# A change to a kernel

A Trainium2 kernel in raw Bass. Each change is traced through the code before it is run; then its result is given, and at the end why.

## The inputs

From the reference program:

~~~python
kernel_name = 'mk_flamingo_gated_d1_seqx_r4_59e8da'
~~~

The reference program's inputs, by name, type and shape:

~~~text
x: float32 [4, 512, 512]
fside_BxS2xS2_0: float32 [4, 512, 512]
ctx_1024: float32 [4, 512, 256]
g_xattn: float32 [1]
g_ffn: float32 [1]
L0_ffn_gate_w: float32 [16, 512]
L0_ffn_w_gate: float32 [16, 512, 352]
L0_ffn_w_up: float32 [16, 512, 352]
L0_ffn_w_down: float32 [16, 352, 512]
L0_ffn_ws_gate: float32 [512, 704]
L0_ffn_ws_up: float32 [512, 704]
L0_ffn_ws_down: float32 [704, 512]
~~~

## The kernel

This version passes the check below. Parts that the changes do not touch are left out, as marked.

~~~python
from contextlib import ExitStack
import concourse.bass as bass
from concourse import mybir
ALU = mybir.AluOpType
ACT = mybir.ActivationFunctionType
AX = mybir.AxisListType
F32 = mybir.dt.float32
R32 = mybir.dt.float32r
BF16 = mybir.dt.bfloat16
U32 = mybir.dt.uint32
P = 128
BANK = 512
# ... lines 13 to 17 left out
def flamingo_block(nc, x, guw, dw, g_x, g_f, gate_w, w_gate, w_up, w_down, s_gate, s_up, s_down, out):
    B, T, D = x.shape
    I2 = dw.shape[2]
    E, _, I = w_gate.shape
    IS = s_gate.shape[1]
    CAP = 256
    HALF = CAP // P
    J = T // P
# ... lines 26 to 31 stand in the diff
    SREST = IS - MFULL * P
    MS = MFULL + 1
    GU = 2 * IS
    assert T == BANK and D == BANK and 2 * SREST == P and 2 * I2 == D and HALF == 2 and M == 3 and E % 2 == 0
    x_v = x.rearrange("b (p j) d -> b p j d", j=J)
# ... lines 37 to 47 left out
    base = -(-nc.sbuf_base // 32) * 32
    def place(cursor, name, shape, dt=F32):
        n = 2 if dt == BF16 else 4
        for k in shape[1:]:
            n *= k
        at = cursor[0]
        cursor[0] += -(-n // 32) * 32
        return nc.alloc_sbuf_tensor_at(name, shape, dt, offset=at)
    cur = [base]
    x2 = place(cur, "x2", [P, B, J, D])
    ident = place(cur, "ident", [P, P])
    ident_b = place(cur, "ident_b", [P, P], BF16)
    ones = place(cur, "ones", [P, P])
# ... lines 61 to 67 stand in the diff
    tg = place(cur, "tg", [P, 2])
    lg = place(cur, "lg", [P, NT, E])
    gate_hi = place(cur, "gate_hi", [P, C, E], R32)
    gate_lo = place(cur, "gate_lo", [P, C, E], R32)
    wts = place(cur, "wts", [P, 2, NT])
    slots = place(cur, "slots", [P, 2, NT], U32)
    slot_col = place(cur, "slot_col", [P, 2, J, 2], U32)
    idx = place(cur, "idx", [P, HALF, E], U32)
    idx_col = place(cur, "idx_col", [P, 2, HALF], U32)
    region = cur[0]
    w1 = place(cur, "w1", [P, J, D])
    xn = place(cur, "xn", [P, J, D])
    xr = place(cur, "xr", [P, J, D], BF16)
    wr = place(cur, "wr", [P, J, D], BF16)
    q_x = place(cur, "q_x", [P, C, T], BF16)
    q_w = place(cur, "q_w", [P, C, D], BF16)
    diag_a = place(cur, "diag_a", [P, D])
    row_s_a = place(cur, "row_s_a", [P, D])
    row_w_a = place(cur, "row_w_a", [P, D])
# ... lines 87 to 90 left out
    ar = place(cur, "ar", [P, J, I2], BF16)
    wr2 = place(cur, "wr2", [P, J, I2], BF16)
# ... lines 93 to 96 left out
    row_w_b = place(cur, "row_w_b", [P, D])
# ... lines 98 to 116 left out
    cur = [route]
    r_key = place(cur, "r_key", [P, NT, E])
    r_exp = place(cur, "r_exp", [P, NT, E])
    r_oh = [place(cur, f"r_oh{k}", [P, NT, E]) for k in range(2)]
# ... lines 121 to 130 stand in the diff
    raw_gu[0] = place(cur, "raw_gu0", [P, 2, C, I])
    raw_d[0] = place(cur, "raw_d0", [P, M, D])
    w_hi[0] = place(cur, "w_hi0", [P, 2, C, I], R32)
    w_lo[0] = place(cur, "w_lo0", [P, 2, C, I], R32)
    xg[0] = place(cur, "xg0", [P, HALF, D])
    assert cur[0] <= route
    cur = [route]
# ... lines 138 to 141 left out
    cur = [shared]
# ... lines 143 to 151 left out
    cur = [sd_at]
    ex_xhi[1] = place(cur, "ex_xhi1", [P, C, CAP], R32)
    ex_xlo[1] = place(cur, "ex_xlo1", [P, C, CAP], R32)
    for q in range(2):
        eo[q] = place(cur, f"eo{q}", [P, HALF, D])
    ex_hhi = place(cur, "ex_hhi", [P, M, CAP], R32)
    ex_hlo = place(cur, "ex_hlo", [P, M, CAP], R32)
    ex_silu = place(cur, "ex_silu", [P, 2, CAP])
# ... lines 160 to 166 stand in the diff
    with ExitStack() as ctx:
        def sem(name):
            return ctx.enter_context(nc.semaphore(name))
        ps_a = ctx.enter_context(nc.psum_tensor("ps_a", [P, 2, BANK], F32))
        ps_gu = ctx.enter_context(nc.psum_tensor("ps_gu", [P, 2, BANK], F32))
        ps_d = ctx.enter_context(nc.psum_tensor("ps_d", [P, 4, BANK], F32))
        ps_xt = ps_a[:, :, :].rearrange("p u (c n) -> p (u c) n", n=CAP)
        x_in, w1_in, w2_in, gates_in, router_in = (sem(n) for n in ("x_in", "w1_in", "w2_in", "gates_in", "router_in"))
        sgu_in, sd_in = sem("sgu_in"), sem("sd_in")
        x2n_out = sem("x2n_out")
        const_ready, masks_ready, tanh_done = sem("const_ready"), sem("masks_ready"), sem("tanh_done")
        router_t, router_hi, router_lo = sem("router_t"), sem("router_hi"), sem("router_lo")
        sgu_hi, sgu_lo, sdn_hi, sdn_lo = sem("sgu_hi"), sem("sgu_lo"), sem("sdn_hi"), sem("sdn_lo")
        full, free = [sem("full_a"), sem("full_b")], [sem("free_a"), sem("free_b")]
        chain, var_done, rstd_done, ratio_done, root_done, pm_done = (
            [sem(f"{n}_{layer}") for layer in "ab"]
            for n in ("chain", "var_done", "rstd_done", "ratio_done", "root_done", "pm_done"))
        smooth_diag, step_diag, ws_done, x_steps, w_steps, x_scaled, w_scaled, qx_done, qw_done = (
            [sem(f"{n}_{layer}") for layer in "ab"]
            for n in ("smooth_diag", "step_diag", "ws_done", "x_steps", "w_steps", "x_scaled", "w_scaled",
                      "qx_done", "qw_done"))
        xn_done, pmx_done, silu_done, gated_done = sem("xn_done"), sem("pmx_done"), sem("silu_done"), sem("gated_done")
        x2n_done, xt_hi_done, logits_staged = sem("x2n_done"), sem("xt_hi_done"), sem("logits_staged")
        sh_gu, sh_sg, sh_h, sh_hi, sh_lo, sh_ring, sh_sum = (
            sem(n) for n in ("sh_gu", "sh_sg", "sh_h", "sh_hi", "sh_lo", "sh_ring", "sh_sum"))
        rt_key = sem("rt_key")
        rt, r_exp_done, seq_done, rank_done = sem("rt"), sem("r_exp_done"), sem("seq_done"), sem("rank_done")
        pos_done, table_mm, idx_ready, routed = (
            sem("pos_done"), sem("table_mm"), sem("idx_ready"), sem("routed"))
        raw_in = [sem("raw_in0"), sem("raw_in1")]
        xg_in = [sem("xg_in0"), sem("xg_in1")]
        eo_out = [sem("eo_out0"), sem("eo_out1")]
        col_done, ex_xt, ex_xh, ex_x = sem("col_done"), sem("ex_xt"), sem("ex_xh"), sem("ex_x")
        ex_whi, ex_wlo, ex_wdhi, ex_wdlo = sem("ex_whi"), sem("ex_wlo"), sem("ex_wdhi"), sem("ex_wdlo")
        ex_gu, ex_sg, ex_h, ex_hi, ex_lo, ex_d, ex_eo = (
            sem(n) for n in ("ex_gu", "ex_sg", "ex_h", "ex_hi", "ex_lo", "ex_d", "ex_eo"))
        cols_staged = sem("cols_staged")
        slot_cols, got_in, sum_half, summed, out_done = (
            sem("slot_cols"), [sem("got_in0"), sem("got_in1")], sem("sum_half"), sem("summed"), sem("out_done"))
        block = ctx.enter_context(nc.Block())
        LA, LB = 0, 1
# ... lines 208 to 210 left out
        def unit(layer, b, u):
            return COUNT[layer] * b + u + 1
        @block.sync
        def _(sp):
            def load_w1(b):
                sp.dma_start(w1[:], guw_v[b]).then_inc(w1_in, 16)
            def load_w2(b):
                sp.dma_start(w2[:], dw_v[b]).then_inc(w2_in, 16)
            def load_raw(e, q):
                sp.dma_start(raw_gu[q][:, 0], wg_v[e]).then_inc(raw_in[q], 16)
                sp.dma_start(raw_gu[q][:, 1], wu_v[e]).then_inc(raw_in[q], 16)
                sp.dma_start(raw_d[q][:, 0:M - 1, :],
                             w_down[e, 0:(M - 1) * P, :].rearrange("(m p) d -> p m d", p=P)).then_inc(raw_in[q], 16)
                sp.dma_start(raw_d[q][0:ROWS[M - 1], M - 1, :], w_down[e, (M - 1) * P:I, :]).then_inc(raw_in[q], 16)
            def store_x2n(b):
                sp.wait_ge(x2n_done, b + 1)
                sp.dma_start(x2n_v[b], y[:]).then_inc(x2n_out, 16)
            def store_eo(e, q):
                sp.wait_ge(ex_eo, e + 1)
                sp.dma_start(eo_v[e], eo[q][:]).then_inc(eo_out[q], 16)
            sp.dma_start(x2[:, 0], x_v[0]).then_inc(x_in, 16)
            load_w1(0)
            sp.dma_start(y[0:E, 0, :], gate_w).then_inc(router_in, 16)
            sp.dma_start(tg[:, 0:1], g_x.rearrange("(a n) -> a n", a=1).broadcast_to((P, 1))).then_inc(gates_in, 16)
            sp.dma_start(tg[:, 1:2], g_f.rearrange("(a n) -> a n", a=1).broadcast_to((P, 1))).then_inc(gates_in, 16)
            load_w2(0)
            sp.dma_start(x2[:, 1:B], x_v[1:B].rearrange("b p j d -> p b j d")).then_inc(x_in, 16)
            whole, rest = slice(0, MFULL * P), slice(MFULL * P, IS)
            for n, (src, part, at) in enumerate(((sg_v, whole, 0), (su_v, whole, MFULL * P),
                                                 (sg_v, rest, 2 * MFULL * P), (su_v, rest, 2 * MFULL * P + SREST))):
                width = part.stop - part.start
                sp.dma_start(raw_sgu[:, :, at:at + width], src[:, :, part]).then_inc(sgu_in, 16)
            sp.dma_start(raw_sd[:, 0:MFULL, :],
                         s_down[0:MFULL * P, :].rearrange("(m p) d -> p m d", p=P)).then_inc(sd_in, 16)
            sp.dma_start(raw_sd[0:SREST, MFULL, :], s_down[MFULL * P:IS, :]).then_inc(sd_in, 16)
            sp.wait_ge(qw_done[LA], 1)
            load_w1(1)
            with sp.Fori(1, B - 1) as r:
                sp.wait_ge(qw_done[LB], r)
                load_w2(r)
                sp.wait_ge(qw_done[LA], r + 1)
                load_w1(r + 1)
                store_x2n(r - 1)
            sp.wait_ge(qw_done[LB], B - 1)
            load_w2(B - 1)
            store_x2n(B - 2)
            sp.wait_ge(gated_done, B)
            load_raw(0, 0)
            store_x2n(B - 1)
            sp.wait_ge(sh_gu, MS * B)
            load_raw(1, 1)
            def step(e, q):
                sp.wait_ge(ex_whi, e + 1)
                sp.wait_ge(ex_wlo, e + 1)
                sp.wait_ge(ex_wdhi, e + 1)
                sp.wait_ge(ex_wdlo, e + 1)
# ... lines 267 to 276 left out
            sp.wait_ge(eo_out[0], 16 * (E // 2))
            sp.wait_ge(eo_out[1], 16 * (E // 2))
            with sp.Fori(0, B) as b:
                sp.wait_ge(summed, b + 1)
                sp.dma_start(out_v[b], x2[:, b]).then_inc(out_done, 16)
            sp.wait_ge(out_done, 16 * B)
        @block.gpsimd
        def _(pool):
            pool.memset(ident[:], 0.0).then_inc(const_ready, 1)
            pool.memset(ones[:], 1.0).then_inc(const_ready, 1)
            pool.memset(powers[:, 0, :], 0.5).then_inc(const_ready, 1)
            pool.memset(powers[:, 1, :], -0.5).then_inc(const_ready, 1)
            pool.memset(ln_eps[:], LN_EPS).then_inc(const_ready, 1)
            pool.iota(slot_no[:], [[1, CAP]], base=0, channel_multiplier=0,
# ... lines 291 to 299 stand in the diff
                               pattern=[[1, P]], channel_multiplier=-1).then_inc(masks_ready, 1)
            pool.wait_ge(masks_ready, 2)
            pool.tensor_copy(ident_b[:], ident[:]).then_inc(masks_ready, 1)
            def norm_scale(layer, b):
                sm, done = small[layer], rstd_done[layer]
                pool.wait_ge(var_done[layer], b + 1)
                pool.tensor_tensor(sm["var_eps"][:], mv[layer][:, :, 1], ln_eps[:], ALU.add).then_inc(done, 1)
# ... lines 307 to 313 left out
            def smooth_weights(layer, b, w, row, width, u):
                pool.wait_ge(free[layer], unit(layer, b, u))
                pool.tensor_tensor(w[:], w[:], row[:].unsqueeze(1).broadcast_to((P, J, width)),
                                   ALU.mult).then_inc(ws_done[layer], 1)
            def split_shared(c0, c1):
                pool.wait_ge(sgu_hi, 1)
                pool.tensor_tensor(sw_lo[:, c0:c1, :], raw_sgu[:, c0:c1, :], sw_hi[:, c0:c1, :].bitcast(F32),
                                   ALU.subtract).then_inc(sgu_lo, 1)
            def split_shared_down():
# ... lines 323 to 325 left out
                pool.tensor_tensor(sd_lo[0:SREST, MFULL, :], raw_sd[0:SREST, MFULL, :],
                                   sd_hi[0:SREST, MFULL, :].bitcast(F32), ALU.subtract).then_inc(sdn_lo, 1)
# ... lines 328 to 347 left out
            def gather(e, q):
                pool.tensor_copy(idx_col[:, q, :], idx[:, :, e]).then_inc(col_done, 1)
                pool.wait_ge(col_done, e + 1)
                pool.sem_inc(cols_staged, 1)
                for h in range(HALF):
                    pool.indirect_dma_start(xg[q][:, h, :], None, x2n_dram,
                                            bass.IndirectOffsetOnAxis(idx_col[:, q, h:h + 1], 0)).then_inc(xg_in[q], 16)
            def split(e, q):
                pool.wait_ge(ex_whi, e + 1)
                pool.tensor_tensor(w_lo[q][:], raw_gu[q][:], w_hi[q][:].bitcast(F32), ALU.subtract).then_inc(ex_wlo, 1)
            pool.wait_ge(x2n_out, 16 * B)
# ... lines 359 to 366 stand in the diff
                pool.wait_ge(ex_xt, e + 1)
                gather(e + 2, q)
            step(0, 0)
# ... lines 370 to 387 left out
            with pool.Fori(1, B // 2) as r:
                for k in range(2):
                    pool.wait_ge(summed, 2 * r + k - 1)
                    gather_rows(2 * r + k, k)
        @block.scalar
# ... lines 393 to 401 stand in the diff
            def split_shared_down():
                act.wait_ge(sd_in, 32)
                act.activation(sd_hi[:, 0:MFULL, :], raw_sd[:, 0:MFULL, :], ACT.Copy)
                act.activation(sd_hi[0:SREST, MFULL, :], raw_sd[0:SREST, MFULL, :], ACT.Copy).then_inc(sdn_hi, 1)
            def copy_row(layer, b, u, dst, scale=1.0):
                act.wait_ge(full[layer], unit(layer, b, u))
                act.activation(dst[:], bank(layer), ACT.Copy, scale=scale).then_inc(free[layer], 1)
# ... lines 409 to 414 left out
            def rounded(b, src, dst, scaled, done):
                act.wait_ge(scaled, b + 1)
                act.activation(dst[:], src[:], ACT.Copy, bias=-MAGIC).then_inc(done, 1)
            def integers(layer, b, u0, n, dst):
                for u in range(n // 2):
                    act.wait_ge(full[layer], unit(layer, b, u0 + u))
                    act.activation(dst[:, 2 * u:2 * u + 2, :], bank(layer).bitcast(BF16).rearrange("p (c t) -> p c t", c=2),
                                   ACT.Copy).then_inc(free[layer], 1)
            def layer_silu(a):
                act.wait_ge(free[LA], unit(LA, a, A_H + J - 1))
                act.activation(gated[:], xn[:, :, 0:I2], ACT.Silu).then_inc(silu_done, 1)
            def x_hi(b):
                for c in range(C):
                    act.wait_ge(full[LB], unit(LB, b, B_X2T + c))
                    act.activation(xt_hi[:, c, :], bank(LB), ACT.Copy).then_inc(xt_hi_done, 1)
            def logits(b):
                act.wait_ge(full[LB], unit(LB, b, B_LG))
                act.activation(diag_b[0:E, :], bank(LB)[0:E, :], ACT.Copy).then_inc(free[LB], 1)
            def token_logits(b):
                act.wait_ge(full[LB], unit(LB, b, B_LGT))
                act.activation(lg[:].rearrange("p (b j) e -> p b (j e)", j=J)[:, b], bank(LB)[:, 0:J * E],
                               ACT.Copy).then_inc(free[LB], 1)
            def sh(f, m):
                n = MS * f + m
                k = P if m < MFULL else SREST
                act.wait_ge(sh_gu, n + 1)
                if m == MFULL:
                    act.wait_ge(sh_lo, n)
                    act.activation(sh_hid[0:SREST, 1 - m % 2, :], ps_gu[SREST:P, 0, :], ACT.Copy)
                act.activation(sh_hid[0:k, m % 2, :], ps_gu[0:k, 0, :], ACT.Silu).then_inc(sh_sg, 1)
                act.wait_ge(sh_h, n + 1)
                act.wait_ge(sh_ring, n + 1)
                act.activation(sh_hhi[0:k, m % RING, :], sh_hid[0:k, m % 2, :], ACT.Copy).then_inc(sh_hi, 1)
            def iteration(a, b, f):
# ... lines 449 to 459 left out
                if b is not None:
                    quantise(b, w2, small[LB]["w_inv"], wr2, w_steps[LB], w_scaled[LB], qw_done[LB])
                    integers(LB, b, B_QA, C2, q_a)
                    integers(LB, b, B_QW, C2, q_w2)
                sh_chunk(3)
                if b is not None:
                    copy_row(LB, b, B_WSTEP, row_w_b, scale=tg[:, 0:1])
                if a is not None:
                    quantise(a, xn, small[LA]["x_inv"], xr, x_steps[LA], x_scaled[LA], qx_done[LA])
# ... lines 469 to 477 stand in the diff
                if a is not None:
                    layer_silu(a)
                if b is not None:
                    logits(b)
# ... lines 482 to 487 stand in the diff
            with act.Fori(2, B) as r:
                iteration(r, r - 1, r - 2)
            iteration(None, B - 1, B - 2)
            def weights_gu(e, k, q):
                act.wait_ge(raw_in[q], 64 * k + 64)
                act.activation(w_hi[q][:], raw_gu[q][:], ACT.Copy).then_inc(ex_whi, 1)
            def weights_d(e, q):
                act.activation(wd_hi[q][:, 0:M - 1, :], raw_d[q][:, 0:M - 1, :], ACT.Copy)
                act.activation(wd_hi[q][0:ROWS[M - 1], M - 1, :], raw_d[q][0:ROWS[M - 1], M - 1, :],
                               ACT.Copy).then_inc(ex_wdhi, 1)
            def tokens(e, q):
                act.wait_ge(ex_xt, e + 1)
                act.activation(ex_xhi[q][:], ps_xt, ACT.Copy).then_inc(ex_xh, 1)
            def hidden(e, q, m, first):
                n, k = M * e + m, ROWS[m]
                act.wait_ge(ex_gu, n + 1)
                act.activation(ex_silu[0:k, (q + m) % 2, :], ps_gu[0:k, (q + m) % 2, 0:CAP], ACT.Silu).then_inc(ex_sg, 1)
# ... lines 505 to 507 left out
                act.activation(ex_hhi[0:k, m, :], ex_hid[0:k, (q + m) % 2, :], ACT.Copy).then_inc(ex_hi, 1)
            def rows_out(e, k, q):
# ... lines 510 to 512 left out
                act.activation(eo[q][:], ps_d[:, 2 * q:2 * q + 2, :], ACT.Copy).then_inc(ex_eo, 1)
# ... lines 514 to 534 left out
            act.wait_ge(sh_sum, B)
# ... lines 536 to 544 left out
        def _(dve):
            links = [0, 0]
            LINKS = (LINKS_A, LINKS_B)
            def link(ins, layer, b):
# ... lines 549 to 557 stand in the diff
                for j in range(J):
                    last = dve.bn_stats(bn[layer][:, j, :], x2[:, n, j, :])
                link(last, layer, b)
                dve.memset(after_wait[:], 0.0)
# ... lines 562 to 570 left out
            def largest(layer, b, u, dst, width):
                dve.wait_ge(full[layer], unit(layer, b, u))
                dve.tensor_reduce(dst, bank(layer)[:, 0:width * P].rearrange("p (c q) -> p c q", q=P), AX.X,
                                  ALU.max).then_inc(free[layer], 1)
            def ratio(layer, b, u, w_max, x_max):
                sm, width = small[layer], w_max.shape[1]
                w = sm["recip_w"][:, 0:width]
                dve.wait_ge(free[layer], unit(layer, b, u))
                link(dve.tensor_scalar(w, w_max, Q_EPS, None, ALU.max), layer, b)
                link(dve.reciprocal(w, w), layer, b)
                dve.scalar_tensor_tensor(out=sm["ratio"][:, 0:width], in0=x_max, scalar=Q_EPS, in1=w,
                                         op0=ALU.max, op1=ALU.mult).then_inc(ratio_done[layer], 1)
# ... lines 583 to 602 left out
            def first_activations(a):
                dve.wait_ge(full[LA], unit(LA, a, A_RS))
                dve.tensor_tensor(xn[:], xn[:], bank(LA).unsqueeze(1).broadcast_to((P, J, D)),
                                  ALU.mult).then_inc(free[LA], 1)
                dve.wait_ge(free[LA], unit(LA, a, A_RS))
                step_sizes(LA, a, "x", xn, x_steps[LA])
            def second_activations(b):
                dve.wait_ge(free[LB], unit(LB, b, B_S))
# ... lines 611 to 613 left out
            def weight_steps(layer, b, w, diag):
                dve.wait_ge(ws_done[layer], b + 1)
                step_sizes(layer, b, "w", w, w_steps[layer])
                diagonals(layer, diag, "w_step", J).then_inc(step_diag[layer], 1)
            def dequantise(layer, b, u0, j, row, dst):
                dve.wait_ge(full[layer], unit(layer, b, u0 + j))
                dve.scalar_tensor_tensor(out=dst[:, j, :], in0=bank(layer), scalar=small[layer]["x_step"][:, j:j + 1],
                                         in1=row[:], op0=ALU.mult, op1=ALU.mult).then_inc(free[layer], 1)
            def sh(f, m):
                n = MS * f + m
                k = P if m < MFULL else SREST
                dve.wait_ge(sh_sg, n + 1)
                up = ps_gu[:, 1, :] if m < MFULL else sh_hid[0:SREST, 1 - m % 2, :]
                dve.tensor_tensor(sh_hid[0:k, m % 2, :], sh_hid[0:k, m % 2, :], up, ALU.mult).then_inc(sh_h, 1)
                dve.wait_ge(sh_hi, n + 1)
                dve.tensor_tensor(sh_hlo[0:k, m % RING, :], sh_hid[0:k, m % 2, :],
                                  sh_hhi[0:k, m % RING, :].bitcast(F32), ALU.subtract).then_inc(sh_lo, 1)
# ... lines 631 to 636 left out
            def iteration(a, b, f):
                links[:] = [0, 0]
                def sh_chunk(m):
                    if f is not None:
                        sh(f, m)
                if b is not None:
                    dve.wait_ge(w2_in, 16 * b + 16)
                    partial(w2[:], row_w_b[:, 0:I2])
                    dve.wait_ge(gated_done, b + 1)
                    partial(gated[:], row_w_b[:, I2:2 * I2]).then_inc(pm_done[LB], 1)
                if a is not None:
# ... lines 648 to 661 stand in the diff
                if a is not None:
                    dve.wait_ge(xn_done, a + 1)
                    partial(xn[:], diag_a[:]).then_inc(pmx_done, 1)
                    largest(LA, a, A_WT, small[LA]["amax_w"][:], C)
# ... lines 666 to 672 left out
                    weight_steps(LB, b, w2, diag_b)
                if a is not None:
                    smoothing(LA, a, diag_a, row_w_a, C)
                sh_chunk(2)
# ... lines 677 to 695 stand in the diff
                    link(dve.tensor_tensor(x2[:, b], x2[:, b], y[:], ALU.add), LB, b)
                    dve.memset(after_wait[:], 0.0)
                    moments(LB, b, b)
                    normalise(LB, b, y, x2n_done)
                sh_chunk(5)
                for c in range(C):
                    if b is not None:
                        dve.wait_ge(xt_hi_done, C * b + c + 1)
                        dve.tensor_tensor(xt_lo[:, c, :], bank(LB), xt_hi[:, c, :].bitcast(F32),
                                          ALU.subtract).then_inc(free[LB], 1)
                    if a is not None:
                        if c == 0:
                            dve.wait_ge(free[LA], unit(LA, a, A_WSTEP))
                        dequantise(LA, a, A_H, c, row_w_a, xn)
                if a is not None:
                    dve.wait_ge(silu_done, a + 1)
                    dve.tensor_tensor(gated[:], gated[:], xn[:, :, I2:D], ALU.mult).then_inc(gated_done, 1)
                if f is not None:
# ... lines 714 to 719 stand in the diff
            iteration(None, B - 1, B - 2)
            steps = [0]
            def then(ins):
                steps[0] += 1
                ins.then_inc(rt, 1)
                dve.wait_ge(rt, steps[0])
            def per_tile(ap):
                return ap.unsqueeze(2).broadcast_to((P, NT, E))
            last_f = B - 1
            rev = rev_e[:].unsqueeze(1).broadcast_to((P, NT, E))
            T_MAX, T_SUM, T_E, T_W, T_POS = 0, 1, 2, 4, 6
            def top(k):
                return r_top[:, k, :]
            dve.wait_ge(free[LB], unit(LB, B - 1, B_LGT))
# ... lines 734 to 736 left out
            dve.tensor_copy(r_tmp[:], r_key[:]).then_inc(rt_key, 1)
# ... lines 738 to 750 left out
            for b in range(1, B):
                last = dve.tensor_tensor(r_seq[:, 1, b, :], r_seq[:, 1, b - 1, :], r_seq[:, 0, b - 1, :], ALU.add)
                then(last) if b < B - 1 else last.then_inc(seq_done, 1)
# ... lines 754 to 757 left out
            rank = r_rank[:].rearrange("p (b j) e -> p b j e", j=J)
            then(dve.tensor_copy(rank[:, :, 0, :], ps_a[:, 0, 0:B * E].rearrange("p (b e) -> p b e", e=E)))
            for j in range(1, J):
                then(dve.tensor_tensor(rank[:, :, j, :], rank[:, :, j - 1, :], cnt[:, :, j - 1, :], ALU.add))
# ... lines 762 to 782 stand in the diff
                then(dve.scalar_tensor_tensor(out=top(T_POS + k), in0=top(T_E + k), scalar=-float(CAP),
                                              in1=top(T_POS + k), op0=ALU.mult, op1=ALU.add))
                then(dve.tensor_copy(slots[:, k, :], top(T_POS + k)))
            dve.wait_ge(r_exp_done, 1)
            then(dve.tensor_reduce(top(T_SUM), r_exp[:], AX.X, ALU.add))
# ... lines 788 to 796 left out
            def weights_d(e, q):
# ... lines 798 to 801 left out
                dve.tensor_tensor(wd_lo[q][0:k, M - 1, :], raw_d[q][0:k, M - 1, :], wd_hi[q][0:k, M - 1, :].bitcast(F32),
                                  ALU.subtract).then_inc(ex_wdlo, 1)
            def tokens(e, q):
                dve.wait_ge(ex_xh, e + 1)
                dve.tensor_tensor(ex_xlo[q][:], ps_xt, ex_xhi[q][:].bitcast(F32), ALU.subtract).then_inc(ex_x, 1)
            def hidden(e, q, m):
                n, k = M * e + m, ROWS[m]
                dve.wait_ge(ex_sg, n + 1)
                dve.tensor_tensor(ex_hid[0:k, (q + m) % 2, :], ex_silu[0:k, (q + m) % 2, :],
                                  ps_gu[0:k, (q + m) % 2, CAP:2 * CAP], ALU.mult).then_inc(ex_h, 1)
                dve.wait_ge(ex_hi, n + 1)
                dve.tensor_tensor(ex_hlo[0:k, m, :], ex_hid[0:k, (q + m) % 2, :], ex_hhi[0:k, m, :].bitcast(F32),
                                  ALU.subtract).then_inc(ex_lo, 1)
# ... lines 815 to 844 left out
        @block.tensor
        def _(pe):
            def three(dst, a_hi, a_lo, b_hi, b_lo, start, stop):
                pe.matmul(dst, a_hi, b_hi, start=start, stop=False)
# ... lines 849 to 858 stand in the diff
            def turned_maxima(layer, b, u, sem_, src):
                pe.wait_ge(sem_, b + 1)
                empty(layer, b, u)
# ... lines 862 to 871 stand in the diff
                        at = (c % 2 * J + j) * P
                        last = pe.transpose(out16[:, at:at + P], src[:, j, c * P:(c + 1) * P], ident_b[:])
                    if c % 2:
                        last.then_inc(full[layer], 1)
            def row(layer, b, u, sem_, count, diag):
                pe.wait_ge(sem_, count)
                empty(layer, b, u)
                pe.matmul(bank(layer), ones[:], diag[:], start=True, stop=True).then_inc(full[layer], 1)
# ... lines 880 to 884 left out
            def sh_up(f, m, halves=(0, 1)):
                n = MS * f + m
                if halves[0] == 0:
                    if m == 0:
                        pe.wait_ge(free[LB], unit(LB, f, B_X2T + C - 1))
# ... lines 890 to 899 left out
            def sh_down(f, m, tiles=(0, 1, 2, 3)):
                n = MS * f + m
                k = P if m < MFULL else SREST
                if tiles[0] == 0:
                    pe.wait_ge(sh_lo, n + 1)
                for j in tiles:
                    t = slice(j * P, (j + 1) * P)
                    last = three(ps_d[:, j, :], sh_hhi[0:k, m % RING, t], sh_hlo[0:k, m % RING, t],
                                 sd_hi[0:k, m, :], sd_lo[0:k, m, :], m == 0, m == MS - 1)
                if tiles[-1] == J - 1:
                    last.then_inc(sh_ring, 1)
            def iteration(a, b, f):
                def up(*chunk):
                    if f is not None:
                        sh_up(f, *chunk)
                def down(*chunk):
                    if f is not None:
                        sh_down(f, *chunk)
# ... lines 918 to 923 left out
                def turned_tokens(c):
                    if b is not None:
                        empty(LB, b, B_X2T + c)
                        for j in range(J):
                            last = pe.transpose(bank(LB)[:, j * P:(j + 1) * P], y[:, j, c * P:(c + 1) * P], ident[:])
                        last.then_inc(full[LB], 1)
                up(0, (0,))
# ... lines 931 to 939 stand in the diff
                if a is not None:
                    turned_maxima(LA, a, A_XT, pmx_done, diag_a)
                up(2)
                down(1)
                if a is not None:
# ... lines 945 to 954 stand in the diff
                second_product(0)
                up(4, (0,))
                second_product(1)
                up(4, (1,))
# ... lines 959 to 971 stand in the diff
                turned_tokens(0)
                first_product(0)
                down(4, (0, 1))
                turned_tokens(1)
                first_product(1)
# ... lines 977 to 985 stand in the diff
                        pe.wait_ge(router_lo, 1)
                    for c in range(C):
                        last = three(bank(LB)[0:E, :], gate_hi[:, c, :], gate_lo[:, c, :], xt_hi[:, c, :], xt_lo[:, c, :],
                                     c == 0, c == C - 1)
                    last.then_inc(full[LB], 1)
                    empty(LB, b, B_LGT)
                    pe.sem_inc(logits_staged, 1)
                    for j in range(J):
                        last = pe.transpose(bank(LB)[:, j * E:(j + 1) * E], diag_b[0:E, j * P:(j + 1) * P], ident[0:E, 0:E])
# ... lines 995 to 1000 stand in the diff
            pe.wait_ge(sdn_hi, 1)
            pe.wait_ge(sdn_lo, 1)
            with pe.Fori(2, B) as r:
                iteration(r, r - 1, r - 2)
            iteration(None, B - 1, B - 2)
# ... lines 1006 to 1014 left out
            sh_down(f, 1)
            def table(n0, n1):
                for n in range(n0, n1):
# ... lines 1018 to 1036 stand in the diff
                    for h in range(HALF):
                        last = pe.transpose(ps_xt[:, c, h * P:(h + 1) * P], xg[q][:, h, c * P:(c + 1) * P], ident[:])
                last.then_inc(ex_xt, 1)
            def up(e, q, m, first=False):
                n, k = M * e + m, ROWS[m]
                if m == 0:
                    pe.wait_ge(ex_x, e + 1)
                    pe.wait_ge(ex_whi, e + 1)
                    pe.wait_ge(ex_wlo, e + 1)
                if not first or m == 2:
                    pe.wait_ge(ex_h, n - 1)
                u = (q + m) % 2
                for g in range(2):
                    for c in range(C):
                        i = slice(m * P, m * P + k)
                        last = three(ps_gu[0:k, u, g * CAP:(g + 1) * CAP], w_hi[q][:, g, c, i], w_lo[q][:, g, c, i],
                                     ex_xhi[q][:, c, :], ex_xlo[q][:, c, :], c == 0, c == C - 1)
                last.then_inc(ex_gu, 1)
            def down(e, q, m, evicted=True):
                n, k = M * e + m, ROWS[m]
                pe.wait_ge(ex_lo, n + 1)
                if m == 0:
                    pe.wait_ge(ex_wdlo, e + 1)
                    if evicted:
                        pe.wait_ge(ex_eo, e - 1)
                for h in range(HALF):
                    t = slice(h * P, (h + 1) * P)
                    last = three(ps_d[:, 2 * q + h, :], ex_hhi[0:k, m, t], ex_hlo[0:k, m, t],
                                 wd_hi[q][0:k, m, :], wd_lo[q][0:k, m, :], m == 0, m == M - 1)
                last.then_inc(ex_d, 1)
            def step(e, k, q, first=False, last=False, evicted=True):
# ... lines 1068 to 1070 left out
                up(e, q, 1, first)
                down(e, q, 0, evicted)
                if not last:
                    turn_tokens(e + 1, k + q, 1 - q)
                up(e, q, 2, first)
# ... lines 1076 to 1081 stand in the diff
            step(2, 1, 0)
            with pe.Fori(1, E // 2 - 1) as r:
                step(2 * r + 1, r, 1)
                step(2 * r + 2, r + 1, 0)
# ... lines 1086 to 1104 left out
~~~

## The check

Each version is built for the chip and then run in the instruction-level simulator with its race detector on. The run must end, and the outputs must be finite and agree with the reference within bounds. A version can fail by a data race, a semaphore race, a deadlock, NaN or inf, wrong values, a read of memory that it has not written, or a refusal by the build. The simulator fills memory that was never written with NaN and refuses most reads of bytes that still belong to an earlier tile. The race detector takes semaphore waits and drains, with what follows from them, as order. Queue order serves between TensorE's matmuls and transposes, except in the row-tile case below; on another engine it does not order a compute instruction's write after an earlier compute instruction's read, whatever the distance. It also counts as data races, when nothing orders them, two engines on one PSUM bank and 32-partition quadrant, reads included; two matmuls from different row tiles of one tiling mode into one bank and quadrant; and two Pool instructions in which different Q7 cores both read or both write the same 16 partitions, the cores being counted from each operand's start partition. A wait on an engine's compute instruction covers its earlier compute instructions. Most reads of SBUF or PSUM bytes last written under another tensor's name are refused, padding included.

## Change 1, to the kernel above

~~~diff
--- before.py
+++ after.py
@@ -26,6 +26,7 @@
     C = D // P
     C2 = I2 // P
     NT = B * J
+    NPOS = 16
     M = -(-I // P)
     ROWS = [min(P, I - m * P) for m in range(M)]
     MFULL = IS // P
@@ -61,7 +62,7 @@
     before = place(cur, "before", [P, P])
     slot_no = place(cur, "slot_no", [P, CAP])
     rev_e = place(cur, "rev_e", [P, E])
-    tok_no = place(cur, "tok_no", [P, NT])
+    tok_parts = place(cur, "tok_parts", [P, 3, NT])
     powers = place(cur, "powers", [P, 2, J])
     ln_eps = place(cur, "ln_eps", [P, J])
     after_wait = place(cur, "after_wait", [P, 1])
@@ -121,10 +122,10 @@
     r_tmp = place(cur, "r_tmp", [P, NT, E])
     r_cnt = place(cur, "r_cnt", [P, NT, E])
     r_rank = place(cur, "r_rank", [P, NT, E])
-    r_tok = [place(cur, f"r_tok{k}", [P, NT, E]) for k in range(2)]
+    r_tok = [place(cur, f"r_tok{k}", [P, NT, 3, E], BF16) for k in range(2)]
     r_seq = place(cur, "r_seq", [P, 2, B, E])
     r_top = place(cur, "r_top", [P, 12, NT])
-    pos_oh = place(cur, "pos_oh", [P, 4, CAP])
+    pos_oh = place(cur, "pos_oh", [P, NPOS, CAP], BF16)
     assert cur[0] <= shared
     cur = [region]
     raw_gu, raw_d, w_hi, w_lo, wd_hi, wd_lo, ex_xhi, ex_xlo, eo, xg = ([None, None] for _ in range(10))
@@ -160,7 +161,7 @@
     ex_hid = place(cur, "ex_hid", [P, 2, CAP])
     cur = [region]
     got = place(cur, "got", [P, 2, J, 2, D])
-    A_WT, A_XT, A_S, A_RS, A_QX, A_QW, A_WSTEP, A_H, A_UNITS = 0, 1, 2, 3, 4, 6, 8, 9, 13
+    A_WT, A_XT, A_S, A_RS, A_WSTEP, A_QX, A_QW, A_H, A_UNITS = 0, 1, 2, 3, 4, 5, 7, 9, 13
     B_T, B_S, B_QA, B_QW, B_WSTEP, B_Y, B_X2T, B_LG, B_LGT, B_UNITS = 0, 1, 2, 3, 4, 5, 9, 13, 14, 15
     LINKS_A, LINKS_B = 9, 11
     RING = 3
@@ -291,9 +292,10 @@
                       allow_small_or_imprecise_dtypes=True).then_inc(const_ready, 1)
             pool.iota(rev_e[:], [[-1, E]], base=E, channel_multiplier=0,
                       allow_small_or_imprecise_dtypes=True).then_inc(const_ready, 1)
-            pool.iota(tok_no[:], [[T, B], [1, J]], base=0, channel_multiplier=J,
-                      allow_small_or_imprecise_dtypes=True).then_inc(const_ready, 1)
-            pool.wait_ge(const_ready, 8)
+            for n, (pattern, by_p) in enumerate((([[0, B], [0, J]], J), ([[0, B], [1, J]], 0), ([[T, B], [0, J]], 0))):
+                pool.iota(tok_parts[:, n, :], pattern, base=0, channel_multiplier=by_p,
+                          allow_small_or_imprecise_dtypes=True).then_inc(const_ready, 1)
+            pool.wait_ge(const_ready, 10)
             pool.affine_select(out=ident[:], in_=ident[:], compare_op=ALU.not_equal, fill=1.0, base=0,
                                pattern=[[-1, P]], channel_multiplier=1).then_inc(masks_ready, 1)
             pool.affine_select(out=before[:], in_=ones[:], compare_op=ALU.is_gt, fill=0.0, base=0,
@@ -359,8 +361,8 @@
             pool.wait_ge(free[LB], unit(LB, B - 1, B_LGT))
             split(0, 0)
             pool.wait_ge(idx_ready, 1)
+            gather(0, 0)
             pool.wait_ge(routed, 1)
-            gather(0, 0)
             gather(1, 1)
             def step(e, q):
                 split(e + 1, 1 - q)
@@ -393,9 +395,6 @@
         def _(act):
             act.wait_ge(gates_in, 32)
             act.activation(tg[:], tg[:], ACT.Tanh).then_inc(tanh_done, 1)
-            act.wait_ge(router_t, 1)
-            act.activation(gate_hi[:], ps_gu[:, 0, 0:C * E].rearrange("p (c e) -> p c e", c=C),
-                           ACT.Copy).then_inc(router_hi, 1)
             def split_shared():
                 act.wait_ge(sgu_in, 64)
                 act.activation(sw_hi[:], raw_sgu[:], ACT.Copy).then_inc(sgu_hi, 1)
@@ -469,9 +468,9 @@
                     rounded(a, w1, wr, w_scaled[LA], qw_done[LA])
                 sh_chunk(4)
                 if a is not None:
+                    copy_row(LA, a, A_WSTEP, row_w_a)
                     integers(LA, a, A_QX, C, q_x)
                     integers(LA, a, A_QW, C, q_w)
-                    copy_row(LA, a, A_WSTEP, row_w_a)
                 sh_chunk(5)
                 if b is not None:
                     x_hi(b)
@@ -482,6 +481,9 @@
                     token_logits(b)
             act.wait_ge(tanh_done, 1)
             iteration(0, None, None)
+            act.wait_ge(router_t, 1)
+            act.activation(gate_hi[:], ps_gu[:, 0, 0:C * E].rearrange("p (c e) -> p c e", c=C),
+                           ACT.Copy).then_inc(router_hi, 1)
             split_shared()
             iteration(1, 0, None)
             split_shared_down()
@@ -549,9 +551,6 @@
                 links[layer] += 1
                 ins.then_inc(chain[layer], 1)
                 dve.wait_ge(chain[layer], LINKS[layer] * b + links[layer])
-            dve.wait_ge(router_hi, 1)
-            dve.tensor_tensor(gate_lo[:], ps_gu[:, 0, 0:C * E].rearrange("p (c e) -> p c e", c=C),
-                              gate_hi[:].bitcast(F32), ALU.subtract).then_inc(router_lo, 1)
             def partial(src, dst):
                 return dve.tensor_reduce(dst, src.rearrange("p j d -> p d j"), AX.X, ALU.max, apply_absolute_value=True)
             def moments(layer, b, n):
@@ -648,14 +647,14 @@
                     dve.wait_ge(x_in, 16 if b is None else 32)
                     dve.memset(after_wait[:], 0.0)
                     moments(LA, a, a)
-                    dve.wait_ge(w1_in, 16 * a + 16)
-                    partial(w1[:], row_w_a[:]).then_inc(pm_done[LA], 1)
                 if b is not None:
                     w_x = small[LB]["amax_w"]
                     largest(LB, b, B_T, w_x[:], 2 * C2)
                     ratio(LB, b, B_T, w_x[:, 0:C2], w_x[:, C2:2 * C2])
                 sh_chunk(0)
                 if a is not None:
+                    dve.wait_ge(w1_in, 16 * a + 16)
+                    partial(w1[:], row_w_a[:]).then_inc(pm_done[LA], 1)
                     normalise(LA, a, xn, xn_done)
                 if b is not None:
                     smoothing(LB, b, diag_b, diag_b[:, I2:2 * I2], C2)
@@ -677,19 +676,24 @@
                 if a is not None:
                     first_activations(a)
                 sh_chunk(3)
+                if b is not None:
+                    if not (isinstance(b, int) and b == 0):
+                        dve.wait_ge(x2n_out, 16 * b)
+                    dve.wait_ge(free[LB], unit(LB, b, B_WSTEP))
+                    dequantise(LB, b, B_Y, 0, row_w_b, y)
                 if a is not None:
                     weight_steps(LA, a, w1, diag_a)
+                if b is not None:
+                    dequantise(LB, b, B_Y, 1, row_w_b, y)
+                if a is not None:
                     dve.wait_ge(w_steps[LA], a + 1)
                     for j in range(J):
                         last = dve.tensor_scalar(w1[:, j, :], w1[:, j, :], small[LA]["w_inv"][:, j:j + 1], MAGIC,
                                                  ALU.mult, ALU.add)
                     last.then_inc(w_scaled[LA], 1)
                 if b is not None:
-                    if not (isinstance(b, int) and b == 0):
-                        dve.wait_ge(x2n_out, 16 * b)
-                    dve.wait_ge(free[LB], unit(LB, b, B_WSTEP))
-                    for j in range(J):
-                        dequantise(LB, b, B_Y, j, row_w_b, y)
+                    dequantise(LB, b, B_Y, 2, row_w_b, y)
+                    dequantise(LB, b, B_Y, 3, row_w_b, y)
                 sh_chunk(4)
                 if b is not None:
                     dve.wait_ge(free[LB], unit(LB, b, B_Y + J - 1))
@@ -714,6 +718,9 @@
                     sh_add(f)
                 assert links[LA] in (0, LINKS_A) and links[LB] in (0, LINKS_B), links
             iteration(0, None, None)
+            dve.wait_ge(router_hi, 1)
+            dve.tensor_tensor(gate_lo[:], ps_gu[:, 0, 0:C * E].rearrange("p (c e) -> p c e", c=C),
+                              gate_hi[:].bitcast(F32), ALU.subtract).then_inc(router_lo, 1)
             iteration(1, 0, None)
             with dve.Fori(2, B) as r:
                 iteration(r, r - 1, r - 2)
@@ -762,21 +769,22 @@
             for k in range(2):
                 then(dve.tensor_tensor(r_tmp[:], r_oh[k][:], r_rank[:], ALU.mult))
                 then(dve.tensor_reduce(top(T_POS + k), r_tmp[:], AX.X, ALU.add))
-                then(dve.tensor_tensor(r_tok[k][:], r_oh[k][:], per_tile(tok_no[:]), ALU.mult))
+                for n in range(3):
+                    then(dve.tensor_tensor(r_tok[k][:, :, n, :], r_oh[k][:], per_tile(tok_parts[:, n, :]), ALU.mult))
             for n in range(2 * NT):
                 i, k = divmod(n, 2)
-                if n >= 4:
-                    dve.wait_ge(table_mm, n - 3)
-                dve.tensor_scalar(pos_oh[:, n % 4, :], slot_no[:], top(T_POS + k)[:, i:i + 1], None,
+                if n >= NPOS:
+                    dve.wait_ge(table_mm, n - NPOS + 1)
+                dve.tensor_scalar(pos_oh[:, n % NPOS, :], slot_no[:], top(T_POS + k)[:, i:i + 1], None,
                                   ALU.is_equal).then_inc(pos_done, 1)
-                if n == 9:
+                if n == NPOS - 1:
                     sh(last_f, 2)
-                if n == 19:
-                    sh(last_f, 3)
+            sh(last_f, 3)
             dve.wait_ge(table_mm, 2 * NT)
             for h in range(HALF):
-                last = dve.tensor_copy(idx[:, h, :], ps_a[:, h, 0:E])
-            last.then_inc(idx_ready, 1)
+                last = dve.tensor_reduce(r_tmp[:, h, :], ps_a[:, h, 0:3 * E].rearrange("p (n e) -> p e n", e=E), AX.X, ALU.add)
+            then(last)
+            dve.tensor_copy(idx[:], r_tmp[:, 0:HALF, :]).then_inc(idx_ready, 1)
             sh(last_f, 4)
             for k in range(2):
                 then(dve.tensor_scalar(top(T_POS + k), top(T_POS + k), float(CAP - 1), float(E * CAP), ALU.min, ALU.add))
@@ -849,10 +857,6 @@
                 pe.matmul(dst, a_hi, b_lo, start=False, stop=False)
                 return pe.matmul(dst, a_lo, b_hi, start=False, stop=stop)
             pe.wait_ge(masks_ready, 3)
-            pe.wait_ge(router_in, 16)
-            for c in range(C):
-                last = pe.transpose(ps_gu[:, 0, c * E:(c + 1) * E], y[0:E, 0, c * P:(c + 1) * P], ident[0:E, 0:E])
-            last.then_inc(router_t, 1)
             def empty(layer, b, u):
                 if u > 0 or not (isinstance(b, int) and b == 0):
                     pe.wait_ge(free[layer], unit(layer, b, u) - 1)
@@ -862,10 +866,10 @@
                 for c in range(C):
                     last = pe.transpose(bank(layer)[:, c * P:(c + 1) * P], src[:, c * P:(c + 1) * P], ident[:])
                 last.then_inc(full[layer], 1)
-            def turned_integers(layer, b, u0, n, sem_, src):
+            def turned_integers(layer, b, u0, c0, sem_, src):
                 pe.wait_ge(sem_, b + 1)
                 out16 = bank(layer).bitcast(BF16)
-                for c in range(n):
+                for c in (c0, c0 + 1):
                     if c % 2 == 0:
                         empty(layer, b, u0 + c // 2)
                     for j in range(J):
@@ -931,9 +935,9 @@
                 if b is not None:
                     turned_maxima(LB, b, B_T, pm_done[LB], row_w_b)
                 up(0, (1,))
+                up(1)
                 if a is not None:
                     turned_maxima(LA, a, A_WT, pm_done[LA], row_w_a)
-                up(1)
                 if b is not None:
                     row(LB, b, B_S, smooth_diag[LB], b + 1, diag_b)
                 down(0)
@@ -945,10 +949,10 @@
                     row(LA, a, A_S, smooth_diag[LA], 2 * a + 1, diag_a)
                     row(LA, a, A_RS, smooth_diag[LA], 2 * a + 2, row_w_a)
                 if b is not None:
-                    turned_integers(LB, b, B_QA, C2, qx_done[LB], ar)
+                    turned_integers(LB, b, B_QA, 0, qx_done[LB], ar)
                 up(3, (0,))
                 if b is not None:
-                    turned_integers(LB, b, B_QW, C2, qw_done[LB], wr2)
+                    turned_integers(LB, b, B_QW, 0, qw_done[LB], wr2)
                 up(3, (1,))
                 if b is not None:
                     row(LB, b, B_WSTEP, step_diag[LB], b + 1, diag_b)
@@ -959,13 +963,18 @@
                 second_product(2)
                 down(2, (0, 1))
                 second_product(3)
+                if a is not None:
+                    row(LA, a, A_WSTEP, step_diag[LA], a + 1, diag_a)
+                    turned_integers(LA, a, A_QX, 0, qx_done[LA], xr)
                 down(2, (2, 3))
                 if a is not None:
-                    turned_integers(LA, a, A_QX, C, qx_done[LA], xr)
-                down(3)
-                if a is not None:
-                    turned_integers(LA, a, A_QW, C, qw_done[LA], wr)
-                    row(LA, a, A_WSTEP, step_diag[LA], a + 1, diag_a)
+                    turned_integers(LA, a, A_QX, 2, qx_done[LA], xr)
+                down(3, (0, 1))
+                if a is not None:
+                    turned_integers(LA, a, A_QW, 0, qw_done[LA], wr)
+                down(3, (2, 3))
+                if a is not None:
+                    turned_integers(LA, a, A_QW, 2, qw_done[LA], wr)
                 up(5)
                 if b is not None:
                     pe.wait_ge(x2n_done, b + 1)
@@ -977,9 +986,10 @@
                 down(4, (2, 3))
                 turned_tokens(2)
                 first_product(2)
+                down(5, (0, 1))
                 turned_tokens(3)
                 first_product(3)
-                down(5)
+                down(5, (2, 3))
                 if b is not None:
                     empty(LB, b, B_LG)
                     if isinstance(b, int) and b == 0:
@@ -995,6 +1005,10 @@
                     last.then_inc(full[LB], 1)
             pe.sem_inc(sh_ring, RING)
             iteration(0, None, None)
+            pe.wait_ge(router_in, 16)
+            for c in range(C):
+                last = pe.transpose(ps_gu[:, 0, c * E:(c + 1) * E], y[0:E, 0, c * P:(c + 1) * P], ident[0:E, 0:E])
+            last.then_inc(router_t, 1)
             iteration(1, 0, None)
             pe.wait_ge(sgu_hi, 1)
             pe.wait_ge(sgu_lo, 2)
@@ -1018,19 +1032,18 @@
                     i, k = divmod(n, 2)
                     pe.wait_ge(pos_done, n + 1)
                     for h in range(HALF):
-                        last = pe.matmul(ps_a[:, h, 0:E], pos_oh[:, n % 4, h * P:(h + 1) * P], r_tok[k][:, i, :],
+                        last = pe.matmul(ps_a[:, h, 0:3 * E], pos_oh[:, n % NPOS, h * P:(h + 1) * P],
+                                         r_tok[k][:, i].rearrange("p n e -> p (n e)"),
                                          start=(n == 0), stop=(n == 2 * NT - 1))
                     last.then_inc(table_mm, 1)
-            table(0, 10)
+            table(0, NPOS)
             sh_up(f, 3)
             sh_down(f, 2)
-            table(10, 20)
+            table(NPOS, 2 * NT)
             sh_up(f, 4)
             sh_down(f, 3)
-            table(20, 2 * NT)
             sh_up(f, 5)
             sh_down(f, 4)
-            sh_down(f, 5)
             def turn_tokens(e, k, q):
                 pe.wait_ge(xg_in[q], 32 * k + 32)
                 for c in range(C):
@@ -1076,6 +1089,7 @@
                 down(e, q, 1)
             pe.wait_ge(idx_ready, 1)
             turn_tokens(0, 0, 0)
+            sh_down(f, 5)
             pe.wait_ge(sh_sum, B)
             step(0, 0, 0, first=True, evicted=False)
             step(1, 0, 1, evicted=False)
~~~

### Trace

1. Hunks in order.
   - `NPOS = 16` is added.
   - `tok_no` becomes `tok_parts` [P,3,NT].
   - `r_tok` becomes BF16 [P,NT,3,E], and `pos_oh` becomes BF16 [P,16,CAP].
   - A_ units are renumbered: WSTEP 4, QX 5, QW 7.
   - Three iotas replace one, and the `const_ready` wait goes from 8 to 10.
   - `gather(0, 0)` moves ahead of `routed`.
   - Router work on ACT, DVE and PE moves after `iteration(0, None, None)`.
   - ACT `copy_row(LA, a, A_WSTEP, ...)` moves ahead of the integers.
   - DVE `partial(w1...)` moves after `sh_chunk(0)`, and B_Y dequantise is split around `weight_steps(LA...)`.
   - Table loops and the `idx` computation change.
   - `turned_integers` takes `c0`.
   - PE `up(1)`, A_WSTEP, `down(3)` and `down(5)` are interleaved, and the final `sh_down(f, 5)` follows `turn_tokens(0, 0, 0)`.

2. Token parts. Part 0 is 4p (0 to 508, seven significant bits), part 1 is j (0 to 3), and part 2 is 512b. Each has few significant bits, so bf16 holds it exactly for the batch counts involved. The sum 512b+4p+j equals the old `[[T, B], [1, J]]` with multiplier J. The counted increments are 5 memsets, `slot_no`, `rev_e` and 3 iotas, which is 10. That matches the wait.

3. Table arithmetic. `r_tok[k][:, :, n, :]` is written for n = 0, 1, 2, so all 3E columns exist before the matmul reads them flattened as `(n e)`. The output `ps_a[:, h, 0:3 * E]` uses one bank per h, with `start=(n == 0)` in each. The matching view `"p (n e) -> p e n"` sums the three parts over X, in FP32. One-hot products keep a single nonzero addend per column, and an empty slot still gives 0. `then(last)` waits before `idx` is converted, and the earlier h is covered by the later one's completion.

4. Slot reuse. For n=16, slot 0 is rewritten after `table_mm` >= 1, the count left by matmul 0. For n=17 the wait is 2. For the last n=2NT-1 it is 2NT-16, the count left by the matmul that used that slot. Does the loop lock with the shared chunks? DVE finishes n=15 and runs `sh(last_f,2)`. PE finishes `table(0,16)`, then `sh_up(3)` and `sh_down(2)`, which need only chunk 2. PE then runs the remaining table while DVE fills it. `sh(last_f,3)` follows, with its up-projection already issued. This closes.

5. Router move. Does anything overwrite `y` before PE reads the gate rows? The first DVE write to `y` is B_Y in `iteration(1, 0, None)`, after DVE waits `router_hi`, which follows `router_t`, set by the PE transposes. `ps_gu` is not used by chunks until f exists, and PE waits `router_lo` at the first logits. The removed DVE wait also carried order from the constants. In iteration 0, `largest` waits a PE `full` set after PE's `masks_ready` wait, before the diagonals that would use `ident`. The norm constants go through Pool's own wait. ACT's first reads of bank contents likewise follow PE.

6. Unit renumbering. PE emits A_WSTEP (unit 4), QX 5 and 6, QW 7 and 8, then A_H at 9. ACT consumes in that same order. `turned_integers(..., 0, ...)` covers c=0,1 and unit u0; c0=2 covers c=2,3 and unit u0+1. LB has C2=2, so the single call suffices. DVE's wait before A_H is now 13a+5, the free that the row copy makes, so `row_w_a` is ready.

7. Is there a cycle through the new order? DVE runs `sh_chunk(3)`, B_Y 0, weight steps, B_Y 1, scaling `w1`, B_Y 2 and 3, then `sh_chunk(4)`. PE runs the four second products with `up(4)` and half of `down(2)` between them, `second_product(1)` to `second_product(3)` and `up(4)` each waiting on a DVE step already earlier in that list. PE then emits WSTEP, whose `step_diag` came before B_Y 1. ACT reaches the WSTEP copy after rounding `w1` and after `sh_chunk(4)`. That chunk's ring wait, 6f+5 with 3 preloaded, needs downs 0 and 1, already issued. QX unit 0 waits for that copy. `up(5)` comes after QW, and ACT's chunk 5 after its integers. No cycle appears.

8. The `x2n_out` wait moved earlier. At block b it needs the store of b-1. SP issues that in trip r=b after `qw_done[LA]` >= b+1, which the previous iteration supplies, and `qw_done[LB]` >= b, also earlier. For b=B-1, `store_x2n(B - 2)` follows `qw_done[LB]` >= B-1. This closes.

9. DVE `partial(w1...)` after `sh_chunk(0)`: PE now issues `up(1)` before waiting for `pm_done[LA]`, and chunk 0 on DVE precedes that increment. The two agree. `partial` writes `row_w_a` no earlier than before.

10. `down(5, (0, 1))` before `turned_tokens(3)`: `sh_lo` for chunk 5 comes from DVE before its xt loop, and each `ps_d` tile j has its own bank, so splitting the tiles keeps each accumulation in chunk order.

11. The tail. `gather(0, 0)` reads `idx` after `idx_ready`. `xg0` lies in the region ending at or below `route`, whose layer uses precede the free[LB] LGT wait and `idx_ready`. PE's turn into `ps_a` waits `idx_ready`, after DVE's reads. `sh_down(f, 5)` now waits behind that gather, and the gather behind `split(0, 0)`, which needs `ex_whi` from ACT. Does ACT give `ex_whi` before `act.wait_ge(sh_sum, B)`? The call sits in lines left out. Likewise unseen is whether `ex_xhi0` aliases chunk-5 operands. The printed `load_raw(0, 0)` is issued at `gated_done`, early, and the gather's move ahead of `routed` only lets it start earlier.

12. Space: `pos_oh` grows from 4096 to 8192 bytes, and `r_tok` by 4·NT·E in total. The `shared` bound is asserted, but its value is not printed.

13. Forecast: no printed line yields a fault. The riskiest new access is the first token turn ahead of `sh_down(f, 5)`. It is ordered against the table reads by `idx_ready`, with `sh_sum` still guarding the `ps_d` reuse. The residue is the unseen ACT tail and the space assertion. A pass is expected.

Verdict before the run: it passes the check (chance of passing: 77 in 100).

### Result

The version failed with a semaphore race.

~~~text
SemaphoreRace: DVE (I-1210) waits for semaphore $100 x_in >= 16, which can be met by SP (I-173) (incremented it to 16) and also by SP (I-179) (incremented it to 32): on hardware the wait may pass after either.
~~~

## Trying a fix

DVE's first `dve.wait_ge(x_in, 16 ...)`, in `iteration(0, None, None)`, counts SP's load of `x2[:, 0]` (I-173, to 16). SP issues the load of `x2[:, 1:B]` (I-179, to 32) six DMAs later with no wait between, so it is ordered after neither the counted increment nor DVE's wait. Before the change, DVE first waited for `router_hi`, behind ACT, PE and `router_in`, the completion of a DMA later in SP's queue than I-173; moving that wait behind iteration 0 removed this order. One repair is to order I-179 after I-173's completion. An SP wait just before I-179 does so, keeps the router move, and leaves every count on `x_in` intact. Of the other printed startup counts, `gates_in`, `sgu_in` and `sd_in` are waited for in full, and the next `w1_in` and `w2_in` loads wait for `qw_done`.

~~~diff
--- before.py
+++ after.py
@@ -236,4 +236,5 @@
             sp.dma_start(tg[:, 1:2], g_f.rearrange("(a n) -> a n", a=1).broadcast_to((P, 1))).then_inc(gates_in, 16)
             load_w2(0)
+            sp.wait_ge(x_in, 16)
             sp.dma_start(x2[:, 1:B], x_v[1:B].rearrange("b p j d -> p b j d")).then_inc(x_in, 16)
             whole, rest = slice(0, MFULL * P), slice(MFULL * P, IS)
~~~

SP now issues the increment to 32 only after the increment to 16 has landed, so DVE's wait for 16 is unambiguous. The new wait cannot deadlock, because the first load depends on nothing, and no count or address changes. The remaining risk is a fault hidden behind this early one: other order lost with the `router_hi` wait, or the unseen ACT tail against `sh_down(f, 5)`. The printed lines show neither, so a pass is likelier. Chance of passing: 80 in 100.

The patched version passed the check.

The run confirms that ordering the second `x2` load behind the first clears the message and that the check finds no further fault; the patched version was not run on a chip. The patch cures the fault and keeps the router move. It gives up the overlap of the two loads, and SP also issues its later loads only after this wait. Separate semaphores for the two loads, with DVE's wait split to match, would keep that overlap.

## Why change 1 failed

For a wait for at least a count, an uncounted increment is safe when it is ordered after the wait or after the increments that the wait counted, and races only when it is ordered after neither. Before the change, the `router_hi` chain had likely already settled the first load for DVE.

The Trainium skill's DMA page says that two DMAs in flight on one semaphore can fill the count from the later one's early engines, leaving stale data. On a chip the wait could thus pass before `x2[:, 0]` has fully landed. The page also denies completion order per issuing engine, so the old chain may not have covered all 16 engines on silicon; that was not run.

The trace in hindsight. Step 5 examined the removed `dve.wait_ge(router_hi, 1)` only for `y`, `ps_gu` and the constants: "The removed DVE wait also carried order from the constants." No step visited `dve.wait_ge(x_in, 16 if b is None else 32)`, which stands as context in the diff and becomes DVE's first cross-engine wait in iteration 0. Listing the increments of `x_in` in the SP block, and following `router_hi` back to `router_in`, would have shown what the move exposed. Step 13's "no printed line yields a fault" was therefore false. The recounts in steps 2, 4 and 6 hold. The trace named no second fault, and the patched version showed none in the check.

To carry over. When a wait is moved later on an engine, trace its chain back to the DMA queue and recheck each later wait that it preceded. A wait for 16 on a semaphore that two unordered DMAs raise is a semaphore race in the check, unless the second increment is ordered after that wait or, as was likely here before the change, an earlier wait already covers the first of them.
